# A change to a kernel

A Trainium2 kernel in raw Bass for eight cores. Each change is traced through the code before it is run; then its result is given, and at the end why.

## The inputs

From the reference program:

~~~python
kernel_name = 'mk_adaln_d1_jaxref_1024_7c2897'
def setup_inputs(seed: int = 0):
    np.random.seed(seed)
    _w = jnp.asarray
    def _L0_attn_setup():
        import jax, jax.numpy as jnp
        import numpy as np
        B, L, D = (4, 4096, 1024)
        NEG_BIG = -1e+30
        def log_g(x):
            return jnp.where(x >= 0.0, jnp.log(jax.nn.relu(x) + 0.5), -jax.nn.softplus(-x))
        key = jax.random.key(seed)
        ks = jax.random.split(key, 4)
        std = np.sqrt(2.0 / D)
        x = jax.random.normal(ks[0], (B, L, D), dtype=jnp.float32)
        W_f = jax.random.normal(ks[1], (D, D), dtype=jnp.float32) * std
        W_i = jax.random.normal(ks[2], (D, D), dtype=jnp.float32) * std
        W_h = jax.random.normal(ks[3], (D, D), dtype=jnp.float32) * std
        b_f = jnp.zeros((D,), dtype=jnp.float32)
        b_i = jnp.zeros((D,), dtype=jnp.float32)
        b_h = jnp.zeros((D,), dtype=jnp.float32)
        return {'x': x, 'W_f': W_f, 'b_f': b_f, 'W_i': W_i, 'b_i': b_i, 'W_h': W_h, 'b_h': b_h}
    _L0_attn_in = _L0_attn_setup()
    def _L0_ffn_setup():
        import jax, jax.numpy as jnp
        import numpy as np
        QB = 127.0
        EPS = 1e-05
        def _ste(x, q):
            return x + jax.lax.stop_gradient(q - x)
        def bitlinear(x, W, b):
            w_scale = jnp.clip(jnp.mean(jnp.abs(W)), EPS, None)
            Wq = _ste(W, jnp.clip(jnp.round(W / w_scale), -1.0, 1.0) * w_scale)
            x_scale = jnp.clip(jnp.max(jnp.abs(x), axis=-1, keepdims=True), EPS, None)
            xq = _ste(x, jnp.clip(jnp.round(x * (QB / x_scale)), -QB - 1.0, QB) * (x_scale / QB))
            return jnp.einsum('bnd,hd->bnh', xq, Wq) + b
        key = jax.random.key(seed)
        k0, k1, k2 = jax.random.split(key, 3)
        B, N, D = (8, 4096, 1024)
        H = int(D * 4.0)
        x = jax.random.normal(k0, (B, N, D), dtype=jnp.float32)
        W1 = jax.random.normal(k1, (H, D), dtype=jnp.float32) * 0.02
        b1 = jnp.zeros((H,), dtype=jnp.float32)
        W2 = jax.random.normal(k2, (D, H), dtype=jnp.float32) * 0.02
        b2 = jnp.zeros((D,), dtype=jnp.float32)
        return {'x': x, 'W1': W1, 'b1': b1, 'W2': W2, 'b2': b2}
    _L0_ffn_in = _L0_ffn_setup()
    _L0_c = _w((lambda *s: np.random.randn(*s).astype(np.float32) * 0.05)(8, 1024))
    _L0_wmod = _w((lambda *s: np.random.randn(*s).astype(np.float32) * 0.05)(1024, 6 * 1024) * (1024 ** -0.5))
    _d = {
        "L0_attn_x": _L0_attn_in["x"],
        "L0_attn_W_f": _L0_attn_in["W_f"],
        "L0_attn_b_f": _L0_attn_in["b_f"],
        "L0_attn_W_i": _L0_attn_in["W_i"],
        "L0_attn_b_i": _L0_attn_in["b_i"],
        "L0_attn_W_h": _L0_attn_in["W_h"],
        "L0_attn_b_h": _L0_attn_in["b_h"],
        "L0_ffn_W1": _L0_ffn_in["W1"],
        "L0_ffn_b1": _L0_ffn_in["b1"],
        "L0_ffn_W2": _L0_ffn_in["W2"],
        "L0_ffn_b2": _L0_ffn_in["b2"],
        "L0_c": _L0_c,
        "L0_wmod": _L0_wmod,
    }
    _x0 = _d["L0_attn_x"]
    _d["L0_attn_x"] = jax.random.normal(jax.random.fold_in(jax.random.key(seed), 1), (8, 2048, 1024), dtype=_x0.dtype)
    del _x0
    return _d
~~~

## The kernel

This version passes the check below. Parts that the changes do not touch are left out, as marked.

~~~python
import numpy as np
import concourse.bass as bass
import concourse.mybir as mybir
from concourse.bass_utils import run_bass_kernel_spmd
F32 = mybir.dt.float32
BF16 = mybir.dt.bfloat16
F16 = mybir.dt.float16
FP8 = mybir.dt.float8e4
U16 = mybir.dt.uint16
AF = mybir.ActivationFunctionType
ALU = mybir.AluOpType
AX = mybir.AxisListType
B, L, D, HID = 8, 2048, 1024, 4096
KC = D // 128
HC = HID // 128
NT = 512
# ... lines 17 to 22 stand in the diff
MAGIC = 12582912.0
class Count:
    def __init__(self):
        self.n = 0
# ... lines 27 to 43 stand in the diff
        jobs += [("mod", 40 + i), ("abs", 1, 20 + i)]
    jobs += [("abs", 1, i) for i in range(28, 32)]
    jobs += [("tern", 1, i) for i in range(32)]
    return jobs
# ... lines 48 to 53 stand in the diff
        return nc.dram_tensor(name, shape, dt, kind="ExternalInput").ap()
    xL = din("xL", [T, 128, KC * NT])
    cpack = din("cpack", [128, 68])
    idn = din("idn", [128, 128])
    wmx = din("wmx", [KC, 128, 3 * 1024])
    w1T = din("w1T", [HC, 128, 1024])
    w2T = din("w2T", [HC, 128, 1024])
    wmodC = din("wmodC", [48, 128, 1024])
    cB = din("cB", [128, 1024])
    out_img = nc.dram_tensor("out_img", [KC, 128, L], F32, kind="ExternalOutput").ap()
    w2qd = nc.dram_tensor("w2qd", [KC, 128, HC * 128], FP8, kind="Internal").ap()
    def sb(name, shape, dt):
        return nc.alloc_sbuf_tensor(name, shape, dt).ap()
    X = sb("X", [128, T * KC * NT], BF16)
    HS = [sb("HS0", [128, KC * NT], BF16), sb("HS1", [128, KC * NT], BF16)]
    W1Q = sb("W1Q", [128, HC * 1024], FP8)
# ... lines 70 to 72 left out
    IDF = sb("IDF", [128, 128], F32)
    IDB = sb("IDB", [128, 128], BF16)
    ONB = sb("ONB", [128, 128], BF16)
    ONF = sb("ONF", [128, 128], F32)
    MB = sb("MB", [128, NT], BF16)
    RB = sb("RB", [128, NT], BF16)
    MSQ = sb("MSQ", [128, NT], F32)
    B127 = sb("B127", [128, NT], BF16)
# ... lines 81 to 99 stand in the diff
    WSV = sb("WSV", [128, 2], F32)
    WSI = sb("WSI", [128, 2], F32)
    STM = sb("STM", [128, 4], F32)
    STR = sb("STR", [128, 4], F32)
# ... lines 104 to 110 stand in the diff
    CBC = W1Q[:, 20 * 1024:24 * 1024].bitcast(F32)
# ... lines 112 to 137 stand in the diff
    sCN = sem("consts")
    sON = sem("ones")
    sX = [sem("x_tile%d" % t) for t in range(T)]
    sMW = [sem("mw%d" % e) for e in range(KC)]
# ... lines 142 to 146 left out
    sA = sem("act_chain")
    sSil = sem("silu_c")
# ... lines 149 to 155 stand in the diff
    sVr = sem("ln_var")
    sRs = sem("ln_rstd")
    sNa = sem("ln_norm_dve")
# ... lines 159 to 171 stand in the diff
    sTm = sem("tern_round")
    sTq = sem("tern_sign")
# ... lines 174 to 176 left out
    sDg = sem("scale_diag")
    sBc = sem("scale_bc")
    sBv = sem("scale_evac")
    sXq = sem("x_quant")
# ... lines 181 to 187 left out
    def xt(t, k=None, n=1):
        o = t * KC * NT
        if k is None:
            return X[:, o:o + KC * NT]
        return X[:, o + k * NT:o + (k + n) * NT]
    def ch(buf, k, n=1):
        return buf[:, k * NT:(k + n) * NT]
    def wide(ap, n):
        return ap.rearrange("p (n c) -> p n c", n=n)
    def rep(ap, n):
        return ap.unsqueeze(1).to_broadcast([128, n, NT])
    def slot(s):
        return MODC[:, s * 8:(s + 1) * 8]
    def ring_slot(n):
        return RG[n % RING]
    def ring_wait(E, n):
        E.wait_ge(sRing[n % RING], 16 * (n // RING + 1))
    def item_abs(m, i):
        return job_index("abs", m, i)
    def item_tern(m, i):
        return job_index("tern", m, i)
    def wait_ring_free(E, n):
# ... lines 210 to 212 left out
        job = JOBS[p]
        if job[0] == "mod":
            E.wait_ge(sMod, job[1] + 1)
# ... lines 216 to 222 stand in the diff
            return wmodC[job[1]]
        return (w1T if job[1] == 0 else w2T)[job[2]]
    def sync_program(E):
        def load_item(n):
            wait_ring_free(E, n)
            E.dma_start(out=ring_slot(n), in_=job_source(n)).then_inc(sRing[n % RING], 16)
# ... lines 229 to 233 left out
        def load_w2q(n):
            d = n % KC
# ... lines 236 to 243 stand in the diff
                load_item(t2 + 4 * d + i)
            if d >= 2:
# ... lines 246 to 255 left out
        E.wait_ge(sOD[0], 16 * (T * KC // 2))
        E.wait_ge(sOD[1], 16 * (T * KC // 2))
    def gpsimd_program(E):
# ... lines 259 to 274 stand in the diff
            E.wait_ge(sWsc, m + 1)
            E.tensor_scalar(ring_slot(n), ring_slot(n), WSI[:, m:m + 1], MAGIC,
                            ALU.mult, ALU.add).then_inc(sTm, 1)
# ... lines 278 to 286 left out
                store_w2q(d - 1)
        store_w2q(KC - 1)
# ... lines 289 to 338 stand in the diff
                E.wait_ge(sTq, 2 * p + 2)
            if p == 0:
# ... lines 341 to 348 left out
        def ffn2_group(t, d):
# ... lines 350 to 358 left out
            for kc in range(HC):
                if d == 0 and kc % 4 == 0:
                    E.wait_ge(sHq, 8 * t + kc // 4 + 1)
                i = E.matmul(PS[4 + n % 2][:, :], W2S[n % 2][:, kc * 128:(kc + 1) * 128],
                             ch(H1[t % 2], kc), start=(kc == 0), stop=(kc == HC - 1))
            i.then_inc(sF2, 1)
# ... lines 365 to 402 stand in the diff
            if p == 1:
                E.wait_ge(sBv, 1)
                E.wait_ge(sX2, 16)
                stats(5, xt(1))
            if p == 11:
                E.wait_ge(sMn, 6)
                E.wait_ge(sVr, 6)
# ... lines 410 to 412 left out
        for p in range(NP):
            ffn1_pair(1, p)
            if p == 3:
                E.wait_ge(sBv, 2)
# ... lines 417 to 419 left out
            if p == 13:
                E.wait_ge(sBv, 3)
                E.wait_ge(sX2, 24)
# ... lines 423 to 425 left out
        for t in range(T):
            for d in range(KC):
# ... lines 428 to 432 left out
                if t < 2 and d == 2:
                    E.wait_ge(sVr, 7 + t)
                    scale_bcast(3 + 2 * t)
                if t < 2 and d == 4:
                    E.wait_ge(sBv, 4 + 2 * t)
# ... lines 438 to 440 left out
                if t == 2 and d == 0:
                    E.wait_ge(sBv, 7)
# ... lines 443 to 445 left out
            if t < 2:
                for p in range(NP):
                    ffn1_pair(t + 2, p)
                    if t == 0 and p == 12:
                        E.wait_ge(sBv, 5)
                        E.wait_ge(sX2, 32)
                        stats(7, xt(3))
    def scalar_program(E):
# ... lines 454 to 460 stand in the diff
            slot_sq = SQ if n < 5 else HS[(n % 4) % 2]
            if 1 <= n < 5:
                E.wait_ge(sSt, n)
            E.activation(ch(slot_sq, 4 * half, 4), src, AF.Square).then_inc(sSq, 1)
        def mean(n):
# ... lines 466 to 500 stand in the diff
            E.activation(ring_slot(n), ring_slot(n), AF.Abs,
                         accum_out=ABS[m][:, i:i + 1]).then_inc(sAbA, 1)
        def tern_sign(m, i):
            n = item_tern(m, i)
            E.wait_ge(sTm, 32 * m + i + 1)
            if m == 0:
                if i == 20:
                    E.wait_ge(sCb, 1)
                dst = W1Q[:, i * 1024:(i + 1) * 1024]
            else:
                d = i // 4
                if i == 0:
                    E.wait_ge(sMod, 48)
                dst = W2S[d % 2][:, (i % 4) * 1024:(i % 4 + 1) * 1024]
                if i % 4 == 0:
                    E.wait_ge(sX2, 32)
                    if d >= 2:
                        E.wait_ge(sF2, d - 1)
                        E.wait_ge(sWs[d % 2], 16 * (d // 2))
            E.activation(dst, ring_slot(n), AF.Sign, bias=-MAGIC,
# ... lines 521 to 528 stand in the diff
                E.wait_ge(sX2, 32)
            if p == 0 and t >= 2:
                E.wait_ge(sF2, 8 * (t - 1))
            E.wait_ge(sE1, g + 1)
            for c in range(2):
                hc = 2 * p + c
                E.activation(ch(H1[t % 2], hc), ch(ET[g % 2], c), AF.Gelu,
                             bias=B1V[:, hc:hc + 1]).then_inc(sGe, 1)
        E.wait_ge(sX[0], 16)
        squares(0, 0, xt(0, 0, 4))
        squares(0, 1, xt(0, 4, 4))
        mean(0)
# ... lines 541 to 585 stand in the diff
                for r in range(2):
                    tern_sign(0, n_tern)
# ... lines 588 to 597 left out
        n_abs = 8
# ... lines 599 to 631 left out
    def vector_program(E):
        q_ = Count()
        def small(i):
            i.then_inc(sV, q_.up())
        def settle():
            E.wait_ge(sV, q_.n)
# ... lines 638 to 655 stand in the diff
            E.wait_ge(sRs, n + 1)
            small(E.tensor_tensor(wide(ch(buf, 4 * half, 4), 4), wide(src, 4), rep(MB, 4),
                                  ALU.subtract))
        def norm_mul(n, half, last):
            buf = HS[(n % 4) % 2]
            settle()
            i = E.tensor_tensor(wide(ch(buf, 4 * half, 4), 4), wide(ch(buf, 4 * half, 4), 4),
                                rep(RB, 4), ALU.mult)
            if last:
                i.then_inc(sNa, 1)
            else:
                small(i)
        def affine(n, k, mul, add, done):
            c = ch(HS[(n % 4) % 2], k)
            E.tensor_scalar(c, c, mul[:, k:k + 1], add[:, k:k + 1], ALU.mult,
                            ALU.add).then_inc(done, 1)
        def sign_floor(dst, src, extra):
            small(E.tensor_scalar(dst[:], src, 0.0, 2.0, ALU.is_ge, ALU.mult))
            small(E.tensor_scalar(TMPa[:], src, -1.0, None, ALU.mult))
            settle()
            small(E.tensor_scalar(dst[:], dst[:], -1.0, extra, ALU.add, ALU.mult))
            small(E.tensor_tensor(TMPa[:], TMPa[:], src, ALU.max))
# ... lines 678 to 725 stand in the diff
            if m == 1:
                small(E.tensor_scalar(GBW[:], GB[:], WSV[:, 1:2], None, ALU.mult))
                settle()
        mc_ = Count()
        def combine(c, mx):
            settle()
            if c >= 1:
                E.wait_ge(sTp, c)
                E.wait_ge(sBc, c)
            E.tensor_tensor(MC, mx[:, 0:NT], mx[:, NT:2 * NT], ALU.max).then_inc(sMc, mc_.up())
        def scales(c, m):
# ... lines 737 to 743 stand in the diff
            small(E.reciprocal(STR[:], STM[:]))
            settle()
# ... lines 746 to 749 left out
                                  VB[:].unsqueeze(2).to_broadcast([128, 4, 128]), ALU.mult))
            settle()
# ... lines 752 to 758 stand in the diff
            c = wide(ch(buf, k, 4), 4)
            c16 = wide(ch(buf, k, 4).bitcast(F16), 4)
            small(E.tensor_tensor(c16, c, rep(B127, 4), ALU.mult))
            settle()
            E.tensor_scalar(c, c16, MAGIC, -MAGIC, ALU.add, ALU.add).then_inc(done, 1)
        def h2_norm(n, half):
            t = n - 4
            norm_sub(n, half, xt(t, 4 * half, 4))
            norm_mul(n, half, half == 1)
            if half == 0:
                settle()
            else:
                E.wait_ge(sNa, n + 1)
            for k in range(4 * half, 4 * half + 4):
                affine(n, k, CB1, slot(3), sH2)
# ... lines 774 to 776 left out
        def h2_max(n):
            buf = HS[(n % 4) % 2]
            tmp = SQ[:, 0:2 * NT] if n == 4 else AB
            E.wait_ge(sH2, 8 * (n - 3))
            E.wait_ge(sMc, mc_.n)
            settle()
            magnitude(LMX[:], ch(buf, 0, 2))
            for k in (2, 4, 6):
                settle()
                magnitude(tmp, ch(buf, k, 2))
                settle()
                small(E.tensor_tensor(LMX[:], LMX[:], tmp, ALU.max))
        def x_quant(t, c):
            E.wait_ge(sBv, c + 1)
            quant(HS[t % 2], 0, sXq)
            quant(HS[t % 2], 4, sXq)
# ... lines 793 to 800 stand in the diff
                            rep(BS1[t % 2], 2), ALU.mult).then_inc(sE1, 1)
# ... lines 802 to 812 left out
        def h_quant(t, c, k):
            if k == 0:
                E.wait_ge(sBv, c + 1)
            quant(H1[t % 2], 4 * k, sHq)
        def out_evac(t, d):
# ... lines 818 to 822 left out
            E.scalar_tensor_tensor(o, PS[4 + n % 2][:, :], GBW[:, d:d + 1], BS2[t % 2][:],
                                   ALU.mult, ALU.mult).then_inc(sO1, 1)
# ... lines 825 to 873 stand in the diff
        settle()
# ... lines 875 to 975 stand in the diff
                h2_norm(5, 0)
# ... lines 977 to 988 left out
        for p in range(NP):
# ... lines 990 to 992 left out
            if p == 12:
                E.wait_ge(sMod, 48)
# ... lines 995 to 1060 left out
def kernel(L0_attn_x, L0_attn_W_f, L0_attn_b_f, L0_attn_W_i, L0_attn_b_i,
# ... lines 1062 to 1072 left out
    b1 = np.asarray(L0_ffn_b1, dtype=np.float32)
# ... lines 1074 to 1079 left out
    mix = [lay_lhsT(W, KC, KC) for W in (W_f, W_i, W_h)]
# ... lines 1081 to 1113 left out
~~~

## The check

Each version is built for the chip and then run in the instruction-level simulator with its race detector on. The run must end, and the outputs must be finite and agree with the reference within bounds. A version can fail by a data race, a semaphore race, a deadlock, NaN or inf, wrong values, a read of memory that it has not written, or a refusal by the build. The simulator fills memory that was never written with NaN and refuses most reads of bytes that still belong to an earlier tile.

## Change 1, to the kernel above

~~~diff
--- before.py
+++ after.py
@@ -17,6 +17,7 @@
 T = L // NT
 NP = HC // 2
 RING = 5
+PRE = 15
 EPS_LN = 1e-5
 EPS_Q = 1e-5
 QB = 127.0
@@ -27,17 +28,19 @@
     def up(self):
         self.n += 1
         return 1
+ABS_PLAN = {2: "dmaaaammdm", 3: "maaadmmdmd", 4: "dmaaaammdm", 5: "maaadmmdmd", 6: "daaaaddd"}
+ABS_KIND = "".join(c for h in range(2, 7) for c in ABS_PLAN[h] if c != "m")
 def stream_jobs():
-    jobs = [("mod", j) for j in range(24)]
-    n = 0
-    for half, cnt in enumerate((7, 7, 7, 7)):
-        mods = [("mod", 24 + 4 * half + i) for i in range(4)]
-        for i in range(cnt):
-            jobs.append(("abs", 0, n))
-            n += 1
-            if i % 2 == 0:
-                jobs.append(mods.pop(0))
-    jobs += [("abs", 0, i) for i in range(28, 32)]
+    jobs = [("mod", j) for j in range(PRE, 24)]
+    n, m = 0, 24
+    for half in range(2, 7):
+        for c in ABS_PLAN[half]:
+            if c == "m":
+                jobs.append(("mod", m))
+                m += 1
+            else:
+                jobs.append(("abs", 0, n))
+                n += 1
     jobs += [("tern", 0, i) for i in range(32)]
     jobs += [("abs", 1, i) for i in range(20)]
     for i in range(8):
@@ -48,6 +51,25 @@
 JOBS = stream_jobs()
 def job_index(kind, *args):
     return JOBS.index((kind,) + args)
+def bank_users():
+    users = [("st", 0, 0), ("st", 0, 1)]
+    for q in range(4 * 2 * T):
+        users += [("mix", q, gi) for gi in range(3)]
+        t, e = q // 8, q % 8
+        if e == (5 if t == 0 else 4) and t < 3:
+            users += [("st", t + 1, 0), ("st", t + 1, 1)]
+        if q == 8 * 2 + 7:
+            users += [("st", 4, 0), ("st", 4, 1)]
+        if q == 8 * 3 + 3:
+            users += [("abs",)]
+        if q == 8 * 3 + 6:
+            users += [("tp",)]
+        if q == 8 * 3 + 7:
+            users += [("bc", 0), ("bc", 1)]
+    return users
+USERS = bank_users()
+def bank_pos(*user):
+    return USERS.index(user)
 def build_nc():
     nc = bass.Bass("TRN2", target_bir_lowering=False)
     def din(name, shape, dt=F32):
@@ -81,19 +103,17 @@
     BS1a = sb("BS1a", [128, NT], F32)
     SX = sb("SX", [128, 4 * NT], F32)
     LMX = sb("LMX", [128, 2 * NT], BF16)
-    GA2 = sb("GA2", [128, KC], F32)
     MODC = sb("MODC", [128, 48], F32)
     CA1 = sb("CA1", [128, KC], F32)
     CB1 = sb("CB1", [128, KC], F32)
-    GA4 = sb("GA4", [128, KC], F32)
+    GAN = sb("GAN", [128, KC], F32)
     GB = sb("GB", [128, KC], F32)
     GBW = sb("GBW", [128, KC], F32)
     B2G = sb("B2G", [128, KC], F32)
     TMPa = sb("TMPa", [128, KC], F32)
     NBF = sb("NBF", [128, KC], F32)
     NBI = sb("NBI", [128, KC], F32)
-    BHH = sb("BHH", [128, KC], F32)
-    BH2 = sb("BH2", [128, KC], F32)
+    BHP = sb("BHP", [128, KC], F32)
     KL = sb("KL", [128, KC], F32)
     ABS = [sb("ABS1", [128, HC], F32), sb("ABS2", [128, HC], F32)]
     ASUM = sb("ASUM", [128, 2], F32)
@@ -104,7 +124,6 @@
     VB = sb("VB", [128, 4], BF16)
     BS1 = [BS1a, SX[:, 0:NT]]
     BS2 = [SX[:, NT:2 * NT], SX[:, 2 * NT:3 * NT]]
-    DGF = SX[:, 3 * NT:4 * NT]
     MC = MSQ[:, 0:256].bitcast(BF16)
     DGB = MSQ[:, 256:512].bitcast(BF16)
     SQ = W1Q[:, 24 * 1024:32 * 1024].bitcast(BF16)
@@ -112,26 +131,24 @@
     def kib(a, b):
         return R[:, a * 512:b * 512]
     def mw(e):
-        base = {5: 72, 6: 32, 7: 38}.get(e, 6 * e)
-        return kib(base, base + 6)
-    TT = [kib(30, 31), kib(31, 32)]
-    GP = [kib(44 + 2 * i, 46 + 2 * i).bitcast(F32) for i in range(6)]
-    GP.append(kib(78, 80).bitcast(F32))
-    NG = len(GP)
-    S = [SX[:], kib(56, 64).bitcast(F32)]
-    AE, BE = kib(64, 68), kib(68, 72)
-    LB = kib(80, 88).bitcast(F32)
+        return kib(6 * e, 6 * e + 6)
+    G = [kib(48, 56).bitcast(F32), kib(56, 64).bitcast(F32)]
+    S = [kib(64, 72).bitcast(F32), SX[:]]
+    LT = [kib(72, 80).bitcast(F32), kib(80, 88).bitcast(F32)]
+    PRM = [W1Q[:, i * 4096:(i + 1) * 4096].bitcast(F32) for i in range(5)]
+    PRM += [kib(48 + 4 * i, 52 + 4 * i).bitcast(F32) for i in range(10)]
     H1 = [kib(0, 32), kib(32, 64)]
     ET = [kib(64, 68).bitcast(F32), kib(68, 72).bitcast(F32)]
     MX, AB = kib(72, 74), kib(74, 76)
     OT = [kib(76, 78).bitcast(F32), kib(78, 80).bitcast(F32)]
     W2S = [kib(80, 84).bitcast(FP8), kib(84, 88).bitcast(FP8)]
     CBG = kib(80, 84).bitcast(F32)
+    DGF = [kib(72, 74).bitcast(F32)] + [SX[:, 3 * NT:4 * NT]] * 7
     PSALL = nc.alloc_psum_tensor("PS", [128, 8 * NT], F32).ap()
     PS = [PSALL[:, i * NT:(i + 1) * NT] for i in range(8)]
     BFV, BIV, BHV = CPF[:, 0:8], CPF[:, 8:16], CPF[:, 16:24]
     B1V, B2V = CPF[:, 24:56], CPF[:, 56:64]
-    for col, val in ((64, EPS_LN), (65, 1.0), (66, -MAGIC), (67, 0.0)):
+    for col, val in ((64, EPS_LN), (65, -0.5), (66, -MAGIC), (67, 0.0)):
         nc.const_aps.register(F32, val, CPF[:, col:col + 1])
     def sem(name):
         return nc.alloc_semaphore(name)
@@ -149,7 +166,7 @@
     sCb = sem("c_copied")
     sMod = sem("mod_done")
     sGa = sem("ga_done")
-    sDb = sem("wh_doubled")
+    sPr = [sem("early_mod%d" % i) for i in range(PRE)]
     sSq = sem("ln_squares")
     sSt = sem("ln_stats")
     sMn = sem("ln_mean")
@@ -159,13 +176,11 @@
     sHh = sem("h_ready")
     sMix = sem("mix_mm")
     sEvA = sem("mix_evac_act")
-    sG = sem("gate_g")
-    sLn = sem("gate_ln")
     sD = sem("gate_diff")
-    sTh = sem("gate_tanh")
-    sVv = sem("gate_v")
+    sTh = sem("gate_sigmoid")
     sX2 = sem("x2")
     sAbA = sem("abs_act")
+    sAbD = sem("abs_dve")
     sAsum = sem("abs_sum")
     sAmm = sem("abs_mm")
     sWsc = sem("w_scale")
@@ -216,7 +231,31 @@
         elif job[0] == "tern":
             E.wait_ge(sTq, 32 * job[1] + job[2] + 1)
         else:
-            E.wait_ge(sAbA, 32 * job[1] + job[2] + 1)
+            wait_abs(E, job[1], job[2])
+    def wait_abs(E, m, i):
+        if m == 1:
+            E.wait_ge(sAbA, ABS_KIND.count("a") + i + 1)
+        elif ABS_KIND[i] == "a":
+            E.wait_ge(sAbA, ABS_KIND[:i + 1].count("a"))
+        else:
+            E.wait_ge(sAbD, ABS_KIND[:i + 1].count("d"))
+    def bank(*user):
+        return PS[bank_pos(*user) % 8]
+    def wait_bank_free(E, *user):
+        pos = bank_pos(*user) - 8
+        if pos < 0:
+            return
+        u = USERS[pos]
+        if u[0] == "mix":
+            E.wait_ge(sEvA, 3 * u[1] + u[2] + 1)
+        elif u[0] == "st" and u[2] == 0:
+            E.wait_ge(sMn, u[1] + 1)
+        elif u[0] == "st":
+            E.wait_ge(sVr, u[1] + 1)
+        elif u[0] == "abs":
+            E.wait_ge(sWsc, 1)
+        elif u[0] == "tp":
+            E.wait_ge(sDg, 1)
     def job_source(n):
         job = JOBS[n]
         if job[0] == "mod":
@@ -236,8 +275,13 @@
             E.wait_ge(sF2, n - 1)
             E.wait_ge(sWs[d % 2], 16 * (KC // 2))
             E.dma_start(out=W2S[n % 2], in_=w2qd[d]).then_inc(sWl[n % 2], 16)
+        E.dma_start(out=CBC, in_=cB).then_inc(sCN, 16)
+        for j in range(PRE):
+            E.dma_start(out=PRM[j], in_=wmodC[j]).then_inc(sPr[j], 16)
         t2 = item_tern(1, 0)
         for n in range(t2):
+            if JOBS[n] == ("mod", 16):
+                E.wait_ge(sMW[5], 16)
             load_item(n)
         for d in range(KC):
             for i in range(4):
@@ -259,16 +303,20 @@
         E.dma_start(out=wide(xt(0), KC), in_=wide(xL[0], KC)).then_inc(sX[0], 16)
         E.memset(ONB[:], 1.0)
         E.memset(ONF[:], 1.0).then_inc(sON, 1)
-        for e in range(2):
+        E.wait_ge(sPr[5], 16)
+        E.dma_start(out=mw(0), in_=wmx[0]).then_inc(sMW[0], 16)
+        E.wait_ge(sPr[10], 16)
+        E.dma_start(out=mw(1), in_=wmx[1]).then_inc(sMW[1], 16)
+        E.wait_ge(sPr[14], 16)
+        for e in range(2, 4):
             E.dma_start(out=mw(e), in_=wmx[e]).then_inc(sMW[e], 16)
         E.dma_start(out=wide(xt(1), KC), in_=wide(xL[1], KC)).then_inc(sX[1], 16)
-        for e in range(2, 4):
-            E.dma_start(out=mw(e), in_=wmx[e]).then_inc(sMW[e], 16)
         for e in range(4, KC):
             E.dma_start(out=mw(e), in_=wmx[e]).then_inc(sMW[e], 16)
-        for t in (2, 3):
-            E.wait_ge(sMix, 8 * t - 12)
-            E.dma_start(out=wide(xt(t), KC), in_=wide(xL[t], KC)).then_inc(sX[t], 16)
+        E.wait_ge(sMod, 24)
+        E.dma_start(out=wide(xt(2), KC), in_=wide(xL[2], KC)).then_inc(sX[2], 16)
+        E.wait_ge(sMix, 3 * 12)
+        E.dma_start(out=wide(xt(3), KC), in_=wide(xL[3], KC)).then_inc(sX[3], 16)
         def tern_round(m, i):
             n = item_tern(m, i)
             ring_wait(E, n)
@@ -289,50 +337,64 @@
     def tensor_program(E):
         def stats(n, src):
             slot_sq = SQ if n < 5 else HS[(n % 4) % 2]
+            b0, b1 = (bank("st", n, 0), bank("st", n, 1)) if n < 5 else (PS[6], PS[7])
+            if n < 5:
+                wait_bank_free(E, "st", n, 0)
             for k in range(KC):
-                E.matmul(PS[6][:, :], ONB[:], ch(src, k), start=(k == 0), stop=(k == KC - 1))
+                E.matmul(b0[:, :], ONB[:], ch(src, k), start=(k == 0), stop=(k == KC - 1))
+            if n < 5:
+                wait_bank_free(E, "st", n, 1)
             E.wait_ge(sSq, 2 * n + 2)
             for k in range(KC):
-                i = E.matmul(PS[7][:, :], ONB[:], ch(slot_sq, k), start=(k == 0),
+                i = E.matmul(b1[:, :], ONB[:], ch(slot_sq, k), start=(k == 0),
                              stop=(k == KC - 1))
             i.then_inc(sSt, 1)
         def abs_sum(m):
+            b = bank("abs") if m == 0 else PS[6]
+            if m == 0:
+                wait_bank_free(E, "abs")
             E.wait_ge(sAsum, m + 1)
-            E.matmul(PS[6][:, 0:1], ONF[:], ASUM[:, m:m + 1], start=True,
+            E.matmul(b[:, 0:1], ONF[:], ASUM[:, m:m + 1], start=True,
                      stop=True).then_inc(sAmm, 1)
         def max_transposes(c):
+            t = bank("tp") if c == 0 else PS[6]
+            if c == 0:
+                wait_bank_free(E, "tp")
             E.wait_ge(sMc, c + 1)
             for b in range(4):
-                i = E.matmul(PS[6][:, b * 128:(b + 1) * 128], MC[:, b * 128:(b + 1) * 128],
+                i = E.matmul(t[:, b * 128:(b + 1) * 128], MC[:, b * 128:(b + 1) * 128],
                              IDB[:], start=True, stop=True)
             i.then_inc(sTp, 1)
         def scale_bcast(c):
+            b0, b1 = (bank("bc", 0), bank("bc", 1)) if c == 0 else (PS[6], PS[7])
+            if c == 0:
+                wait_bank_free(E, "bc", 0)
+                wait_bank_free(E, "bc", 1)
             E.wait_ge(sDg, c + 1)
-            E.matmul(PS[6][:, :], ONB[:], DGB[:], start=True, stop=True)
-            E.matmul(PS[7][:, :], ONF[:], DGF[:], start=True, stop=True).then_inc(sBc, 1)
+            E.matmul(b0[:, :], ONB[:], DGB[:], start=True, stop=True)
+            E.matmul(b1[:, :], ONF[:], DGF[c][:], start=True, stop=True).then_inc(sBc, 1)
         def mix_group(q):
             t, e = q // 8, q % 8
-            if e == 0:
-                E.wait_ge(sHh, 8 * (t + 1))
             if t == 0:
-                E.wait_ge(sDb, e + 1)
-            if q >= 2:
-                E.wait_ge(sEvA, q - 1)
-                E.wait_ge(sG, q - 1)
+                E.wait_ge(sMW[e], 16)
             for gi in range(3):
+                wait_bank_free(E, "mix", q, gi)
+                b = bank("mix", q, gi)
                 for k in range(KC):
-                    i = E.matmul(PS[3 * (q % 2) + gi][:, :],
+                    if e == 0 and gi == 0:
+                        E.wait_ge(sHh, 8 * t + k + 1)
+                    i = E.matmul(b[:, :],
                                  mw(e)[:, gi * 1024 + k * 128:gi * 1024 + (k + 1) * 128],
                                  ch(HS[t % 2], k), start=(k == 0), stop=(k == KC - 1))
-            i.then_inc(sMix, 1)
+                i.then_inc(sMix, 1)
         def ffn1_pair(t, p):
             g = NP * t + p
             bank = 2 * (g % 3)
             if g >= 3:
                 E.wait_ge(sE1, g - 2)
             else:
-                E.wait_ge(sEvA, 32)
-                E.wait_ge(sG, 32)
+                E.wait_ge(sEvA, 96)
+                E.wait_ge(sBv, 1)
             if bank == 4 and t >= 2:
                 E.wait_ge(sO1, 8 * (t - 1))
             if t == 0:
@@ -365,38 +427,18 @@
         E.wait_ge(sON, 1)
         E.wait_ge(sX[0], 16)
         stats(0, xt(0))
-        for q in range(4):
+        for q in range(8 * T):
+            t, e = q // 8, q % 8
             mix_group(q)
-        E.wait_ge(sX[1], 16)
-        E.wait_ge(sMn, 1)
-        E.wait_ge(sVr, 1)
-        stats(1, xt(1))
-        for q in range(4, 8):
-            mix_group(q)
-        for t in (1, 2):
-            for q in range(8 * t, 8 * t + 3):
-                mix_group(q)
-            E.wait_ge(sX[t + 1], 16)
-            E.wait_ge(sMn, t + 1)
-            E.wait_ge(sVr, t + 1)
-            stats(t + 1, xt(t + 1))
-            for q in range(8 * t + 3, 8 * t + 8):
-                mix_group(q)
-        mix_group(24)
-        mix_group(25)
-        E.wait_ge(sMn, 4)
-        E.wait_ge(sVr, 4)
-        E.wait_ge(sX2, 8)
-        stats(4, xt(0))
-        for q in range(26, 28):
-            mix_group(q)
-        E.wait_ge(sMn, 5)
-        abs_sum(0)
-        for q in range(28, 32):
-            mix_group(q)
-        E.wait_ge(sWsc, 1)
-        E.wait_ge(sVr, 5)
-        max_transposes(0)
+            if e == (5 if t == 0 else 4) and t < 3:
+                stats(t + 1, xt(t + 1))
+            if q == 23:
+                E.wait_ge(sX2, 8)
+                stats(4, xt(0))
+            if q == 27:
+                abs_sum(0)
+            if q == 30:
+                max_transposes(0)
         scale_bcast(0)
         for p in range(NP):
             ffn1_pair(0, p)
@@ -454,7 +496,6 @@
         ca = Count()
         E.dma_start(out=CPF[:], in_=cpack).then_inc(sCN, 16)
         E.dma_start(out=IDF[:], in_=idn).then_inc(sCN, 16)
-        E.dma_start(out=CBC, in_=cB).then_inc(sCN, 16)
         E.wait_ge(sCN, 48)
         E.activation(CBC, CBC, AF.Silu).then_inc(sSil, 1)
         def squares(n, half, src):
@@ -466,35 +507,31 @@
             E.wait_ge(sSt, n + 1)
             if n >= 1:
                 E.wait_ge(sNa, n)
-            E.activation(MB[:], PS[6][:, :], AF.Identity, scale=1.0 / D)
-            E.activation(MSQ[:], PS[6][:, :], AF.Square, scale=1.0 / D).then_inc(sMn, 1)
+            b = bank("st", n, 0) if n < 5 else PS[6]
+            E.activation(MB[:], b[:, :], AF.Identity, scale=1.0 / D)
+            E.activation(MSQ[:], b[:, :], AF.Square, scale=1.0 / D).then_inc(sMn, 1)
         def rstd(n):
             E.wait_ge(sVr, n + 1)
             E.activation(MSQ[:], MSQ[:], AF.Ln, bias=EPS_LN).then_inc(sA, ca.up())
             E.wait_ge(sA, ca.n)
             E.activation(RB[:], MSQ[:], AF.Exp, scale=-0.5).then_inc(sRs, 1)
         def evac(q):
-            e, i = q % 8, q % 4
-            E.wait_ge(sMix, q + 1)
-            if q >= 4 and i == 0:
-                E.wait_ge(sLn, q // 4)
-            E.activation(ch(AE, i), PS[3 * (q % 2)][:, :], AF.Exp, scale=-1.0,
-                         bias=NBF[:, e:e + 1])
-            E.activation(ch(BE, i), PS[3 * (q % 2) + 1][:, :], AF.Exp, scale=-1.0,
-                         bias=NBI[:, e:e + 1])
-            if q >= 2:
-                E.wait_ge(sG, q - 1)
-            E.activation(TT[q % 2], PS[3 * (q % 2) + 2][:, :], AF.Tanh, scale=0.25,
-                         bias=BHH[:, e:e + 1]).then_inc(sEvA, 1)
-        def gate_ln(h):
-            E.wait_ge(sEvA, 4 * (h + 1))
-            if h >= 2:
+            h, e, i = q // 4, q % 8, q % 4
+            if i == 0 and h >= 2:
                 E.wait_ge(sX2, 4 * (h - 1))
-            E.activation(S[h % 2], AE, AF.Ln, bias=1.0)
-            E.activation(LB, BE, AF.Ln, bias=1.0).then_inc(sLn, 1)
-        def gate_tanh(h):
+            E.wait_ge(sMix, 3 * q + 1)
+            E.activation(ch(S[h % 2], i), bank("mix", q, 0)[:, :], AF.Softplus, scale=-1.0,
+                         bias=NBF[:, e:e + 1]).then_inc(sEvA, 1)
+            E.wait_ge(sMix, 3 * q + 2)
+            E.activation(ch(LT[h % 2], i), bank("mix", q, 1)[:, :], AF.Softplus, scale=-1.0,
+                         bias=NBI[:, e:e + 1]).then_inc(sEvA, 1)
+            E.wait_ge(sMix, 3 * q + 3)
+            E.activation(ch(G[h % 2], i), bank("mix", q, 2)[:, :], AF.Identity,
+                         bias=BHP[:, e:e + 1]).then_inc(sEvA, 1)
+        def gate_sig(h):
             E.wait_ge(sD, h + 1)
-            E.activation(S[h % 2], S[h % 2], AF.Tanh, scale=0.5).then_inc(sTh, 1)
+            E.activation(S[h % 2], S[h % 2], AF.Sigmoid, scale=-1.0)
+            E.activation(LT[h % 2], G[h % 2], AF.Sigmoid, bias=-0.5).then_inc(sTh, 1)
         def abs_item(m, i):
             n = item_abs(m, i)
             ring_wait(E, n)
@@ -521,8 +558,9 @@
                          saturate=False).then_inc(sTq, 1)
         def scale_evac(c, bs):
             E.wait_ge(sBc, c + 1)
-            E.activation(B127[:], PS[6][:, :], AF.Identity)
-            E.activation(bs[:], PS[7][:, :], AF.Identity).then_inc(sBv, 1)
+            b0, b1 = (bank("bc", 0), bank("bc", 1)) if c == 0 else (PS[6], PS[7])
+            E.activation(B127[:], b0[:, :], AF.Identity)
+            E.activation(bs[:], b1[:, :], AF.Identity).then_inc(sBv, 1)
         def gelu_pair(t, p):
             g = NP * t + p
             if p == 0 and t == 1:
@@ -541,45 +579,52 @@
         rstd(0)
         n_abs = 0
         n_tern = 0
-        for t in range(T):
-            for s in range(2):
-                h = 2 * t + s
-                for i in range(4):
-                    q = 4 * h + i
-                    evac(q)
-                    if i == 0 and h >= 1:
-                        gate_tanh(h - 1)
-                    half = i - 1 if t == 0 else i
-                    if s == 0 and half in (0, 1):
-                        if half == 0:
-                            if t < 3:
-                                E.wait_ge(sX[t + 1], 16)
-                            else:
-                                E.wait_ge(sX2, 8)
-                        squares(t + 1, half, xt((t + 1) % T, 4 * half, 4))
-                    if t in (1, 2):
-                        for r in range((1, 2, 2, 2)[i]):
+        for h in range(2 * T):
+            t, s = h // 2, h % 2
+            for i in range(4):
+                evac(4 * h + i)
+                if t == 0 and s == 1 and i < 2:
+                    if i == 0:
+                        E.wait_ge(sX[1], 16)
+                    squares(1, i, xt(1, 4 * i, 4))
+                if t in (1, 2) and s == 0 and i in (0, 2):
+                    if i == 0:
+                        E.wait_ge(sX[t + 1], 16)
+                    squares(t + 1, i // 2, xt(t + 1, 2 * i, 4))
+                if h == 5 and i in (0, 2):
+                    if i == 0:
+                        E.wait_ge(sX2, 8)
+                    squares(4, i // 2, xt(0, 2 * i, 4))
+                if h == 6 and i == 0:
+                    mean(4)
+                if i == 1:
+                    if t in (1, 2) and s == 1:
+                        mean(t + 1)
+                        rstd(t + 1)
+                    if h == 6:
+                        rstd(4)
+                    if h >= 1:
+                        gate_sig(h - 1)
+                    if 2 <= h < 7:
+                        for r in range(ABS_PLAN[h].count("a")):
+                            while ABS_KIND[n_abs] != "a":
+                                n_abs += 1
                             abs_item(0, n_abs)
                             n_abs += 1
-                    if t == 3 and s == 0 and i < 2:
-                        for r in range(2):
-                            abs_item(0, n_abs)
-                            n_abs += 1
-                    if t == 3 and s == 1:
-                        for r in range(2):
-                            tern_sign(0, n_tern)
-                            n_tern += 1
-                if s == 0:
-                    mean(t + 1)
-                gate_ln(h)
-                if s == 0:
-                    rstd(t + 1)
-        gate_tanh(7)
-        E.wait_ge(sMix, 32)
+            if h == 1:
+                mean(1)
+                rstd(1)
+        for r in range(4):
+            tern_sign(0, n_tern)
+            n_tern += 1
+        scale_evac(0, BS1[0])
+        gate_sig(7)
+        for r in range(4):
+            tern_sign(0, n_tern)
+            n_tern += 1
         E.wait_ge(sX2, 16)
         squares(5, 0, xt(1, 0, 4))
         squares(5, 1, xt(1, 4, 4))
-        scale_evac(0, BS1[0])
         for p in range(NP):
             gelu_pair(0, p)
             if p < 12:
@@ -638,18 +683,22 @@
         E.wait_ge(sCN, 48)
         small(E.tensor_scalar(NBF[:], BFV, -1.0, None, ALU.mult))
         small(E.tensor_scalar(NBI[:], BIV, -1.0, None, ALU.mult))
-        small(E.tensor_scalar(BH2[:], BHV, 2.0, None, ALU.mult))
-        small(E.tensor_scalar(BHH[:], BHV, 0.5, None, ALU.mult))
+        small(E.tensor_scalar(BHP[:], BHV, 0.5, None, ALU.add))
         small(E.tensor_copy(IDB[:], IDF[:]))
         def mod_col(j):
-            n = job_index("mod", j)
-            ring_wait(E, n)
+            if j < PRE:
+                E.wait_ge(sPr[j], 16)
+                w = PRM[j]
+            else:
+                ring_wait(E, job_index("mod", j))
+                w = ring_slot(job_index("mod", j))
             c = CBG if j >= 40 else CBC
-            E.scalar_tensor_tensor(ring_slot(n)[:], ring_slot(n)[:], 1.0, c, ALU.mult, ALU.mult,
+            E.scalar_tensor_tensor(w[:], w[:], 1.0, c, ALU.mult, ALU.mult,
                                    accum_out=MODC[:, j:j + 1]).then_inc(sMod, 1)
         def var(n):
             E.wait_ge(sMn, n + 1)
-            E.scalar_tensor_tensor(MSQ[:], PS[7][:, :], 1.0 / D, MSQ[:], ALU.mult,
+            b = bank("st", n, 1) if n < 5 else PS[7]
+            E.scalar_tensor_tensor(MSQ[:], b[:, :], 1.0 / D, MSQ[:], ALU.mult,
                                    ALU.subtract).then_inc(sVr, 1)
         def norm_sub(n, half, src):
             buf = HS[(n % 4) % 2]
@@ -678,48 +727,47 @@
             settle()
             small(E.tensor_scalar(TMPa[:], TMPa[:], 0.25, None, ALU.max))
             settle()
-        def gate_g(q):
-            e = q % 8
-            E.wait_ge(sEvA, q + 1)
-            if q >= NG:
-                E.wait_ge(sX2, q - NG + 1)
-            E.scalar_tensor_tensor(GP[q % NG], PS[3 * (q % 2) + 2][:, :], BH2[:, e:e + 1],
-                                   TT[q % 2], ALU.add, ALU.max).then_inc(sG, 1)
         def gate_sub(h):
-            E.wait_ge(sLn, h + 1)
-            E.tensor_tensor(S[h % 2], S[h % 2], LB, ALU.subtract).then_inc(sD, 1)
-        def gate_v(q):
-            g, st = GP[q % NG], ch(S[(q // 4) % 2], q % 4)
-            if q % 4 == 0:
-                E.wait_ge(sTh, q // 4 + 1)
-            E.wait_ge(sG, q + 1)
-            E.scalar_tensor_tensor(g, st, 1.0, g, ALU.add, ALU.mult).then_inc(sVv, 1)
-        def gate_f(h):
-            E.wait_ge(sVv, 4 * (h + 1))
-            small(E.tensor_scalar(S[h % 2], S[h % 2], -0.5, 0.5, ALU.mult, ALU.add))
-        def gate_scan(q):
-            t, e = q // 8, q % 8
-            g = GP[q % NG]
-            if q % 4 == 0:
+            E.wait_ge(sEvA, 12 * (h + 1))
+            E.tensor_tensor(S[h % 2], S[h % 2], LT[h % 2], ALU.subtract).then_inc(sD, 1)
+        def gate_v(h):
+            g = G[h % 2]
+            E.wait_ge(sTh, h + 1)
+            small(E.tensor_tensor(g, g, LT[h % 2], ALU.max))
+            settle()
+            small(E.scalar_tensor_tensor(g, S[h % 2], 1.0, g, ALU.subtract, ALU.mult))
+        def gate_scan(h):
+            t, e = h // 2, 4 * (h % 2)
+            settle()
+            for i in range(4):
+                g = ch(G[h % 2], i)
+                init = 0.0 if t == 0 else KL[:, e + i:e + i + 1]
+                small(E.tensor_tensor_scan(g, ch(S[h % 2], i), g, init, ALU.mult, ALU.add))
+            if t < 3:
                 settle()
-            init = -2.0 if t == 0 else KL[:, e:e + 1]
-            small(E.tensor_tensor_scan(g, ch(S[(q // 4) % 2], q % 4), g, init, ALU.mult, ALU.add))
-        def keep_last(h):
-            settle()
-            for q in range(4 * h, 4 * h + 4):
-                small(E.tensor_copy(KL[:, q % 8:q % 8 + 1], GP[q % NG][:, NT - 1:NT]))
-        def gate_x2a(q):
-            e, g = q % 8, GP[q % NG]
-            small(E.tensor_scalar(g, g, GA4[:, e:e + 1], GA2[:, e:e + 1], ALU.mult, ALU.add))
-        def gate_x2b(q):
-            t, e, g = q // 8, q % 8, GP[q % NG]
-            E.tensor_tensor(xt(t, e), g, xt(t, e), ALU.add).then_inc(sX2, 1)
+                small(E.tensor_copy(KL[:, e:e + 4], wide(G[h % 2], 4)[:, :, NT - 1]))
+        def gate_x2(h):
+            t, e = h // 2, 4 * (h % 2)
+            if h == 0:
+                E.wait_ge(sGa, 1)
+            settle()
+            for i in range(4):
+                x = xt(t, e + i)
+                E.scalar_tensor_tensor(x, ch(G[h % 2], i), GAN[:, e + i:e + i + 1], x, ALU.mult,
+                                       ALU.add).then_inc(sX2, 1)
+        def abs_item(i):
+            n = item_abs(0, i)
+            ring_wait(E, n)
+            E.tensor_reduce(ABS[0][:, i:i + 1], ring_slot(n), AX.X, ALU.add,
+                            apply_absolute_value=True).then_inc(sAbD, 1)
         def abs_total(m):
-            E.wait_ge(sAbA, 32 * (m + 1))
+            wait_abs(E, m, 31)
+            wait_abs(E, m, 28)
             E.tensor_reduce(ASUM[:, m:m + 1], ABS[m][:], AX.X, ALU.add).then_inc(sAsum, 1)
         def w_scale(m):
             E.wait_ge(sAmm, m + 1)
-            small(E.tensor_scalar(WSV[:, m:m + 1], PS[6][:, 0:1], 1.0 / (HID * D), EPS_Q,
+            b = bank("abs") if m == 0 else PS[6]
+            small(E.tensor_scalar(WSV[:, m:m + 1], b[:, 0:1], 1.0 / (HID * D), EPS_Q,
                                   ALU.mult, ALU.max))
             settle()
             E.reciprocal(WSI[:, m:m + 1], WSV[:, m:m + 1]).then_inc(sWsc, 1)
@@ -737,7 +785,8 @@
             E.wait_ge(sTp, c + 1)
             if c >= 1:
                 E.wait_ge(sBc, c)
-            small(E.tensor_reduce(STM[:], wide(PS[6], 4), AX.X, ALU.max))
+            b = bank("tp") if c == 0 else PS[6]
+            small(E.tensor_reduce(STM[:], wide(b, 4), AX.X, ALU.max))
             settle()
             small(E.tensor_scalar(STM[:], STM[:], EPS_Q, None, ALU.max))
             settle()
@@ -752,7 +801,7 @@
             if m == 0:
                 small(E.tensor_scalar(STR[:], STR[:], WSV[:, 0:1], None, ALU.mult))
                 settle()
-            E.tensor_tensor(wide(DGF, 4), IDF[:].unsqueeze(1).to_broadcast([128, 4, 128]),
+            E.tensor_tensor(wide(DGF[c], 4), IDF[:].unsqueeze(1).to_broadcast([128, 4, 128]),
                             STR[:].unsqueeze(2).to_broadcast([128, 4, 128]),
                             ALU.mult).then_inc(sDg, 1)
         def quant(buf, k, done):
@@ -793,8 +842,6 @@
         def ffn1_evac(t, p):
             g = NP * t + p
             E.wait_ge(sF1, g + 1)
-            if g == 0:
-                E.wait_ge(sLn, 8)
             if g >= 2:
                 E.wait_ge(sGe, 2 * (g - 1))
             E.tensor_tensor(wide(ET[g % 2], 2), wide(PSALL[:, 1024 * (g % 3):1024 * (g % 3) + 1024], 2),
@@ -825,49 +872,38 @@
             E.wait_ge(sO1, n + 1)
             E.scalar_tensor_tensor(o, xt(t, d), B2G[:, d:d + 1], o, ALU.add,
                                    ALU.add).then_inc(sO2, 1)
-        def dbl(e):
-            E.wait_ge(sMW[e], 16)
-            w = mw(e)[:, 2048:3072]
-            E.tensor_scalar(w, w, 2.0, None, ALU.mult).then_inc(sDb, 1)
-        def chain(h, step):
-            q = 4 * h
-            if step == 0:
-                gate_sub(h)
-            elif step == 1:
-                for i in range(4):
-                    gate_v(q + i)
-            elif step == 2:
-                gate_f(h)
-                gate_scan(q)
-                gate_scan(q + 1)
-            elif step == 3:
-                gate_scan(q + 2)
-                gate_scan(q + 3)
-                keep_last(h)
-                if h == 0:
-                    E.wait_ge(sGa, 1)
-                settle()
-                gate_x2a(q)
-                gate_x2a(q + 1)
-                settle()
-                gate_x2b(q)
-                gate_x2b(q + 1)
-            else:
-                gate_x2a(q + 2)
-                gate_x2a(q + 3)
-                settle()
-                gate_x2b(q + 2)
-                gate_x2b(q + 3)
+        def plan(h, lo, hi):
+            d = sum(ABS_PLAN[k].count("a") + ABS_PLAN[k].count("d") for k in range(2, h))
+            m = 24 + sum(ABS_PLAN[k].count("m") for k in range(2, h))
+            for n, c in enumerate(ABS_PLAN[h]):
+                if c == "m":
+                    if lo <= n < hi:
+                        mod_col(m)
+                    m += 1
+                else:
+                    if c == "d" and lo <= n < hi:
+                        abs_item(d)
+                    d += 1
+        def ln1_norm(n):
+            for half in range(2):
+                norm_sub(n, half, xt(n, 4 * half, 4))
+                norm_mul(n, half, half == 1)
+                if half == 0:
+                    settle()
+                else:
+                    E.wait_ge(sNa, n + 1)
+                for k in range(4 * half, 4 * half + 4):
+                    affine(n, k, CA1, slot(0), sHh)
         E.wait_ge(sSil, 1)
-        for j in range(4):
+        for j in range(6):
             mod_col(j)
         var(0)
-        for j in range(4, 8):
+        for j in range(6, 9):
             mod_col(j)
         for half in range(2):
             norm_sub(0, half, xt(0, 4 * half, 4))
             norm_mul(0, half, half == 1)
-        for j in range(8, 16):
+        for j in range(9, 16):
             mod_col(j)
         E.wait_ge(sMod, 16)
         small(E.tensor_scalar(CA1[:], slot(1), 1.0, None, ALU.add))
@@ -875,101 +911,71 @@
         E.wait_ge(sNa, 1)
         for k in range(KC):
             affine(0, k, CA1, slot(0), sHh)
-        dbl(0)
-        dbl(1)
-        n_mod = 16
-        for t in range(T):
-            for s in range(2):
-                h = 2 * t + s
-                q = 4 * h
-                if h >= 1:
-                    chain(h - 1, 0)
-                gate_g(q)
-                if t == 0 and s == 0:
-                    dbl(2)
-                if t == 0 and s == 1:
-                    dbl(6)
-                    mod_col(20)
-                    mod_col(21)
-                if h >= 1:
-                    chain(h - 1, 1)
-                if t in (1, 2):
-                    mod_col(16 + 4 * h)
-                gate_g(q + 1)
-                if t == 0 and s == 0:
-                    dbl(3)
-                if t == 0 and s == 1:
-                    dbl(7)
-                    mod_col(22)
-                    mod_col(23)
-                    E.wait_ge(sMod, 24)
-                    sign_floor(GA4, slot(2), 0.25)
-                    small(E.tensor_tensor(GA4[:], GA4[:], TMPa[:], ALU.mult))
-                    settle()
-                    E.tensor_scalar(GA2[:], GA4[:], 2.0, None, ALU.mult).then_inc(sGa, 1)
-                if h >= 1:
-                    chain(h - 1, 2)
-                if t in (1, 2):
-                    mod_col(17 + 4 * h)
-                if t < 3 and s == 1:
-                    norm_sub(t + 1, 0, xt(t + 1, 0, 4))
-                    norm_mul(t + 1, 0, False)
-                if t == 3 and s == 1:
-                    h2_norm(4, 0)
-                gate_g(q + 2)
-                if t == 0 and s == 0:
-                    dbl(4)
-                    mod_col(16)
-                    mod_col(17)
-                if h >= 1:
-                    chain(h - 1, 3)
-                if t in (1, 2):
-                    mod_col(18 + 4 * h)
-                if t < 3 and s == 1:
-                    norm_sub(t + 1, 1, xt(t + 1, 4, 4))
-                    norm_mul(t + 1, 1, True)
-                if t == 3 and s == 0:
-                    abs_total(0)
-                if t == 3 and s == 1:
-                    h2_norm(4, 1)
-                gate_g(q + 3)
-                if s == 0:
+        for h in range(1, 2 * T):
+            t, s = h // 2, h % 2
+            gate_sub(h - 1)
+            if h == 1:
+                gate_v(0)
+                gate_scan(0)
+                var(1)
+                for j in range(16, 20):
+                    mod_col(j)
+                ln1_norm(1)
+                for j in range(20, 24):
+                    mod_col(j)
+                E.wait_ge(sMod, 24)
+                sign_floor(GAN, slot(2), -1.0)
+                E.tensor_tensor(GAN[:], GAN[:], TMPa[:], ALU.mult).then_inc(sGa, 1)
+                gate_x2(0)
+            elif h < 6:
+                if s == 1:
                     var(t + 1)
-                if t == 0 and s == 0:
-                    dbl(5)
-                    mod_col(18)
-                    mod_col(19)
-                if t < 3 and s == 1:
-                    E.wait_ge(sNa, t + 2)
-                    for k in range(KC):
-                        affine(t + 1, k, CA1, slot(0), sHh)
-                if h >= 1:
-                    chain(h - 1, 4)
-                if t in (1, 2):
-                    mod_col(19 + 4 * h)
-                if t == 3 and s == 0:
-                    w_scale(0)
-                if t == 2 and s == 1:
+                    plan(h, 0, 1)
+                    ln1_norm(t + 1)
+                else:
+                    plan(h, 0, 2)
+                gate_v(h - 1)
+                plan(h, 2, 8)
+                gate_scan(h - 1)
+                plan(h, 8, 10)
+                gate_x2(h - 1)
+                if h == 5:
                     E.wait_ge(sMod, 40)
                     small(E.tensor_scalar(CB1[:], slot(4), 1.0, None, ALU.add))
                     settle()
-                if t == 3 and s == 1:
-                    h2_max(4)
-                    combine(0, LMX)
-        chain(7, 0)
-        scales(0, 0)
-        chain(7, 1)
-        x_quant(0, 0)
-        chain(7, 2)
-        chain(7, 3)
-        chain(7, 4)
-        E.tensor_copy(CBG, CBC).then_inc(sCb, 1)
+            elif h == 6:
+                var(4)
+                plan(6, 0, 1)
+                h2_norm(4, 0)
+                h2_norm(4, 1)
+                gate_v(5)
+                plan(6, 1, 8)
+                abs_total(0)
+                gate_scan(5)
+                gate_x2(5)
+            else:
+                h2_max(4)
+                w_scale(0)
+                combine(0, LMX)
+                gate_v(6)
+                scales(0, 0)
+                gate_sub(7)
+                x_quant(0, 0)
+        gate_scan(6)
+        gate_x2(6)
         for p in range(NP):
             if p >= 1:
                 h_mag(0, p - 1)
             ffn1_evac(0, p)
             if p >= 1:
                 h_max(0, p - 1)
+            if p == 0:
+                gate_v(7)
+            if p == 1:
+                gate_scan(7)
+            if p == 2:
+                gate_x2(7)
+                E.tensor_copy(CBG, CBC).then_inc(sCb, 1)
             if p == 4:
                 var(5)
             if p == 6:
~~~

### Trace

1. The diff, hunk by hunk.
- `PRE`, `ABS_PLAN`, `stream_jobs`: early mods leave the ring; abs items are split between ScalarE (`a`) and VectorE (`d`).
- `bank_users`: PSUM banks rotate by position mod 8.
- Buffers: `GAN` and `BHP`; `G`, `S[0]`, `LT`, `PRM`, `DGF[0]` in R or W1Q; four [128,8] tensors go and two come.
- Constants: column 65 of `CPF` is registered as -0.5 instead of 1.0.
- Semaphores: `sPr`, `sAbD` added; `sDb`, `sG`, `sLn`, `sVv` removed; `sMix` and `sEvA` count three per group.
- sync/gpsimd: order of the loads, new waits.
- tensor: bank waits; the straight loop over 32 groups loses its `sX` waits.
- scalar: Softplus and Sigmoid gates. vector: new gate chain.

2. Overlays. `PRM[0..4]` fill W1Q bytes 0 to 20480, just below `CBC`. `PRM[5..14]` fill R from 48 to 88 KiB, over `G`, `S[0]` and `LT`, while `mw` takes 0 to 48. Can evac(0) write `G[0]` while mod_col(5) reads `PRM[5]`? Group 0 needs `sHh`, whose affines follow VectorE's `E.wait_ge(sMod, 16)`, so all 15 are finished.

3. Gate buffers. `G`, `S`, `LT` alternate by h; evac of half h waits `sX2 >= 4*(h-1)`, which follows gate_x2(h-2), so every earlier reader is done. `DGF[0]` is KiB 72 to 74, in `LT[0]`; its last reader, gate_v(6), precedes `scales(0, 0)`, whose settles cover it. `ET` lies on `S[0]`, last read by gate_scan(6), and the settle in gate_x2(6) comes before ffn1_evac(0, 0). `CBG` on `LT[1]` is written after gate_x2(7).

4. Arithmetic. `BHP` is b+0.5, so G = x+0.5. `max(G, sigmoid(x))` is the required g. `(S-1)*g` is -i'g with S = sigmoid(-D), the scan from 0.0 yields -h, and `sign_floor(GAN, slot(2), -1.0)` gives the negated gate. Signs agree, provided that `bias=-0.5` really delivers -0.5.

5. Who writes column 65? `CPF` is filled whole by `E.dma_start(out=CPF[:], in_=cpack)`. The passing version used `bias=1.0` for `ln(1+exp)` and registered that column as 1.0, so the host likely supplied 1.0 there. No hunk touches the host packing; its lines are left out. If the bias is read from that column, `E.activation(LT[h % 2], G[h % 2], AF.Sigmoid, bias=-0.5)` would read 1.0 and compute sigmoid(x+1.5). For x = -1 that is 0.62 instead of 0.27. A gate floor of 0.25 shrinks this to some hundredths in x2. This would be a value fault, visible only at the end and dependent on the bounds.

6. Abs accounting. The plans hold 6, 6, 6, 6 and 8 abs items, 32 in all: 18 `a` and 14 `d`; 16 mods, 24 to 39. Item 28 is the last `a` and 31 the last `d`, so `wait_abs(E, m, 31)` and `wait_abs(E, m, 28)` cover `ABS[0]`. For m = 1 the threshold is 18+i+1, continuing ScalarE's own count. Ring at h=2: items 9 (d), 10 (m), 11–14 (a), 15, 16 (m), 17 (d), 18 (m). Item 16 waits for 11, which ScalarE does after gate_sig(1); gate_sig(1) needs only gate_sub(1). No cycle.

7. Bank rotation. st0 is at 0,1; group q ≤ 5 starts at 2+3q; st1 is at 20,21; group 6 at 22. Group 8 begins at 28, needing position 20, thus `sMn >= 2`; position 29 needs `sVr >= 2`. At the end: abs 94 (bank 6), tp 104 (bank 0), bc 108, 109 (banks 4, 5). Position 102, in group 30, waits `sWsc >= 1`. VectorE reaches w_scale(0) after gate_sub(6), `sEvA >= 84`, and h2_max(4); neither needs group 30. ffn1's first three pairs wait `sEvA >= 96` and `sBv >= 1`. No conflict, no cycle.

8. HS reuse. LN tile 2 overwrites HS[0] after gate_sub(2) saw `sEvA >= 36`, so groups 0 to 11 are complete; tile 3 follows `sEvA >= 60`, tile 4 `sEvA >= 72`. The removed `sMix, 32` before squares(5) is replaced by evac(31)'s wait for 96.

9. The removed `sX` waits on TensorE. stats(n) now runs
`E.matmul(b0[:, :], ONB[:], ch(src, k), ...)` after only `wait_bank_free(E, "st", n, 0)`; the `sSq` wait comes after these eight matmuls. What orders them behind the DMA into `xt(n)`?
 - n=2: position 43 needs 35, group 10 gi 1, `sEvA >= 32`. ScalarE waited `sX[2]` after evac(8), before evac(10). Ordered.
 - n=3: position 69 needs 61, group 18 gi 1. `sX[3]` was waited after evac(16). Ordered.
 - n=1: position 20 needs 12, group 3 gi 1, `sEvA >= 11`. ScalarE's only wait on `sX[1]` is at h=1, i=0, after evac(4). evac(3) precedes it. Not ordered by this route.

10. Other routes for n=1. Group 5's banks, 17 to 19, need at most position 11, again evac(3). `sHh` for tile 0 comes from VectorE, which had not met `sX[1]`. Group 5 waits `sMW[5] >= 16`, and gpsimd issued `xt(1)` before mw(4) and mw(5). Does that order the data? The Trainium skill's DMA page says that DMAs on one queue are not ordered and that the ordering an author has is the completion semaphore of that DMA. It also says that on the gpsimd path all 16 engines post a strongly ordered increment, landing after each engine's earlier writes, so the chip may well deliver the bytes in time. No semaphore of the `xt(1)` transfer itself is waited on, though. The old lines had `E.wait_ge(sX[1], 16)` there; the diff deletes it without replacement on TensorE.

11. Remaining places. `KL` is settled before its next read; `DGF[c]` for c ≥ 1 sits in SX after gate_scan(7). n_tern still reaches 8 before the gelu loop. The Trainium skill does not list Softplus or the `apply_absolute_value` argument, so neither is settled.

12. Forecast. Two faults stand. The first met is the unordered read of tile 1 by stats(1) against its load on gpsimd: no semaphore path from `sX[1]` reaches TensorE, and this holds on every schedule, unless the detector credits same-queue completion through `sMW[5]`. Behind it lies column 65, which would give finite wrong values if the bias is read from it. A data race is the likelier first report, with wrong values next.

Verdict before the run: it fails with a data race (chance of passing: 12 in 100).

### Result

The version passed the check. It also gave the right result on a Trainium2 chip.

## Why change 1 passed

A near version deadlocked:

~~~text
DeadlockException: Deadlock detected!
simulate(): machine quiescent with 5 timeline(s) still parked — deadlock:
  Core 0: PE waits for ACT, ACT waits for PE.
  Core 0: PE is stuck at I-3501 (EventSemaphore, just before kernel.py:349): ln_squares (Sem146) is 9 and must be >= 10. ACT I-2245 (Activation, kernel.py:505) would add 1, but comes 7 instructions after I-2238, where ACT is stuck; 6 more instructions would add to it.
  Core 0: ACT is stuck at I-2238 (EventSemaphore, just before kernel.py:523): mix_mm (Sem153) is 66 and must be >= 67. PE I-3518 (Matmult, kernel.py:386) would add 1, but comes 17 instructions after I-3501, where PE is stuck; 29 more instructions would add to it.
[cut]
~~~

From that version to this one:

~~~diff
--- before.py
+++ after.py
@@ -59,5 +59,5 @@
         if e == (5 if t == 0 else 4) and t < 3:
             users += [("st", t + 1, 0), ("st", t + 1, 1)]
-        if q == 8 * 2 + 5:
+        if q == 8 * 2 + 7:
             users += [("st", 4, 0), ("st", 4, 1)]
         if q == 8 * 3 + 3:
@@ -433,5 +433,5 @@
             if e == (5 if t == 0 else 4) and t < 3:
                 stats(t + 1, xt(t + 1))
-            if q == 21:
+            if q == 23:
                 E.wait_ge(sX2, 8)
                 stats(4, xt(0))
@@ -596,4 +596,6 @@
                         E.wait_ge(sX2, 8)
                     squares(4, i // 2, xt(0, 2 * i, 4))
+                if h == 6 and i == 0:
+                    mean(4)
                 if i == 1:
                     if t in (1, 2) and s == 1:
@@ -610,6 +612,4 @@
                             abs_item(0, n_abs)
                             n_abs += 1
-                if h == 5 and i == 3:
-                    mean(4)
             if h == 1:
                 mean(1)
@@ -618,6 +618,6 @@
             tern_sign(0, n_tern)
             n_tern += 1
+        scale_evac(0, BS1[0])
         gate_sig(7)
-        scale_evac(0, BS1[0])
         for r in range(4):
             tern_sign(0, n_tern)
@@ -960,6 +960,6 @@
                 gate_v(6)
                 scales(0, 0)
+                gate_sub(7)
                 x_quant(0, 0)
-        gate_sub(7)
         gate_scan(6)
         gate_x2(6)
~~~

The near version broke at the order of stats(4) against squares(4). `stats` waits `E.wait_ge(sSq, 2 * n + 2)`, so 10 for n=4. ScalarE supplies the tenth count from `squares(4, i // 2, ...)` at h=5, i=2, which it issues only after evac(22), whose first wait is `sMix` at 3·22+1 = 67.

The near version ran stats(4) at `if q == 21:`, ahead of group 22. The message shows that cycle: PE needs `ln_squares` 10 and has 9, while ACT needs `mix_mm` 67 and has 66. This version uses `if q == 23:`, so group 22 is issued first. `if q == 8 * 2 + 7:` moves the bank positions to match.

By code, the near version had a second cycle, which the printed part of its message does not report. `x_quant(0, 0)` waited for `sBv`; scale_evac(0) stood behind gate_sig(7), which needs `sD` 8; gate_sub(7) stood behind x_quant. Now `gate_sub(7)` precedes `x_quant(0, 0)`, and scale_evac(0) precedes gate_sig(7).

stats(1) is ordered too, by a DMA rule of the Trainium skill. Group 5 waits `sMW[5]`, whose transfer gpsimd issues after `xt(1)`. On that path all 16 engines post an increment that lands after their earlier writes. That the detector credits this is likely; its pass does not show by which route.

The trace in hindsight. Step 10 went wrong. It stated the deciding rule, that the increment is strongly ordered and lands "after each engine's earlier writes", then set it aside because "No semaphore of the `xt(1)` transfer itself is waited on". All 16 engines post on the gpsimd path, so `E.wait_ge(sMW[e], 16)` in group 5 covers the earlier load. The printed order, `xt(1)` and then `for e in range(4, KC)`, showed this before the run. Step 12 then called the read unordered "on every schedule" and made it the first fault; that claim, and the verdict of a data race built on it, were false.

Step 5 inferred from the old `bias=1.0` that column 65 still holds 1.0, and step 12 ranked that as a standing fault. Both runs of this version contradict a fault beyond the bounds; they do not show what the column holds.

Step 7 declared "no cycle" after checking banks and `sWsc`. No step placed stats(4) against squares(4), or gate_sub(7) against x_quant and scale_evac. Those were the real hang risks; printed counts close the first, and the printed program order closes the second. The counts in steps 6 to 9 recompute correctly.

To carry over. When the wait on a load issued by gpsimd is removed, check whether a later gpsimd DMA's full semaphore already orders it, since on that path all 16 engines post after their earlier writes. When work is re-interleaved across engines, place each wait against the queue position of the instruction that meets it.
